# A change to a kernel

A Trainium2 kernel in raw Bass. Each change is traced through the code before it is run; then its result is given, and at the end why.

## The inputs

From the reference program:

~~~python
kernel_name = 'mk_perceiver_d1_seqx_r4_4cc269'
~~~

The reference program's inputs, by name, type and shape:

~~~text
x: float32 [8, 64, 512]
ctx_2048: float32 [8, 1601, 512]
L0_xattn_ln_w: float32 [512]
L0_xattn_ln_b: float32 [512]
L0_xattn_wq: float32 [2048, 512]
L0_xattn_wq_scale: float32 []
L0_xattn_q_in_scale: float32 [512]
L0_xattn_wqx: float32 [2048, 512]
L0_xattn_wqx_scale: float32 []
L0_xattn_qx_in_scale: float32 [512]
L0_xattn_wk: float32 [1024, 512]
L0_xattn_wk_scale: float32 []
L0_xattn_k_in_scale: float32 [512]
L0_xattn_wv: float32 [1024, 512]
L0_xattn_wv_scale: float32 []
L0_xattn_v_in_scale: float32 [512]
L0_xattn_w_kv_x: float32 [2048, 512]
L0_xattn_qln_w: float32 [128]
L0_xattn_qln_b: float32 [128]
L0_xattn_kln_w: float32 [128]
L0_xattn_kln_b: float32 [128]
L0_xattn_qxln_w: float32 [128]
L0_xattn_qxln_b: float32 [128]
L0_xattn_kxln_w: float32 [128]
L0_xattn_kxln_b: float32 [128]
L0_xattn_wproj: float32 [512, 4096]
L0_xattn_proj_w_scale: float32 []
L0_xattn_proj_in_scale: float32 []
L0_xattn_proj_smooth: float32 [4096]
L0_attn_w_qkv: float32 [512, 8192]
L0_attn_w_z: float32 [512, 4096]
L0_attn_w_b: float32 [512, 32]
L0_attn_w_a: float32 [512, 32]
L0_attn_conv_w: float32 [8192, 4]
L0_attn_dt_bias: float32 [32]
L0_attn_a_log: float32 [32]
L0_attn_norm_w: float32 [128]
L0_attn_w_out: float32 [4096, 512]
L0_ffn_gate_w: float32 [8, 512]
L0_ffn_w1: float32 [8, 1024, 512]
L0_ffn_w2: float32 [8, 512, 1024]
L0_ffn_w3: float32 [8, 1024, 512]
~~~

## The kernel

This version passes the check below. Parts that the changes do not touch are left out, as marked.

~~~python
import numpy as np
import concourse.bass as bass
from concourse import mybir
from contextlib import ExitStack
fp32 = mybir.dt.float32
f32r = mybir.dt.float32r
bf16 = mybir.dt.bfloat16
u16 = mybir.dt.uint16
ALU = mybir.AluOpType
ACT = mybir.ActivationFunctionType
AX = mybir.AxisListType
NB, SC, D = 8, 1601, 512
# ... lines 13 to 15 left out
       "smooth": 32, "conv": 64, "norm_w": 320}
NVEC = 321
ROW = {"dt_bias": 0, "a_log": 32, "wq": 64, "wqx": 65, "wk": 66, "wv": 67, "pin": 68, "pw": 69}
# ... lines 19 to 25 stand in the diff
    def __init__(self, sem):
        self.sem, self.n = sem, 0
    def __call__(self, instruction):
# ... lines 29 to 31 left out
class Again:
    def __init__(self, sem, base):
        self.sem, self.base = sem, base
    def at(self, n):
        return self.sem, self.base + n
def program(nc, x_in, vec_in, row_in, const_in, wattn_in, wk_in, wv_in, ctxt_in, ctxr_in, ctxn_in, wproj_in,
            wqkv_in, wz_in, wba_in, wout_in, gate_in, route_in, spare_in, moe_in, out):
    top = ExitStack()
    with top:
        def sem(name):
            return top.enter_context(nc.semaphore(name))
# ... lines 43 to 69 left out
        def bank(i, n=1):
            return ps[:, 512 * i:512 * (i + n)]
        def three(pe, dst, lh, ll, rh, rl, first, last):
            pe.matmul(dst, lh, rh, start=first, stop=False)
            pe.matmul(dst, lh, rl, start=False, stop=False)
            return pe.matmul(dst, ll, rh, start=False, stop=last)
        dv_step, ac_step, pe_step = sem("dv_step"), sem("ac_step"), sem("pe_step")
# ... lines 77 to 83 stand in the diff
        whf = sb12("whf", [128, 4096], f32r)
        wlf = sb12("wlf", [128, 4096], f32r)
        wv, wkh, wkl = (z.rearrange("p (c n) -> p c n", c=4) for z in (wvf[:, :], whf[:, :], wlf[:, :]))
# ... lines 87 to 122 left out
        def s1_sp(sp):
            sp.dma_start(x0[:, :, :], x_in.rearrange("(t p) d -> p t d", p=128)).then_inc(d_x, 16)
            sp.dma_start(vec[:, :], vec_in[:, 0:65]).then_inc(d_vec, 16)
            sp.dma_start(row[:, :], row_in[:, 0:70]).then_inc(d_row, 16)
# ... lines 127 to 138 left out
        def layer_norm_dv(dv, n):
# ... lines 140 to 145 left out
            dv.tensor_scalar(nv[:, :, 0], mv[:, :, 0, 1], 1e-5, None, ALU.add).then_inc(ln_var, 1)
            dv.wait_ge(ln_rs, n + 1)
            for i in range(4):
                dv.tensor_scalar(x0[:, i, :], x0[:, i, :], mv[:, i, 0, 0:1], rs[:, i, 0:1],
                                 ALU.subtract, ALU.mult).then_inc(ln_done, 1)
# ... lines 151 to 156 left out
        def quantize_x_dv(dv, k, part, t):
# ... lines 158 to 166 left out
            dv.tensor_tensor(xq[:, k % 2, :, :], tq1[:, :, :], mb1[:, :, :], ALU.subtract).then_inc(quant_x, 1)
            return t
        def s1_dv(dv):
# ... lines 170 to 176 left out
            for c in range(4):
                dv.wait_ge(x_turned, c + 1)
                dv.tensor_scalar(lnT[:, c, :], bank(c), vec[:, c:c + 1], vec[:, 4 + c:5 + c],
                                 ALU.mult, ALU.add).then_inc(lnT_done, 1)
# ... lines 181 to 186 left out
            for j in range(12):
                s, b0 = j % 2, 4 * (j % 2)
                wsc = row[:, 64 + KIND[j]:65 + KIND[j]]
                if KIND[j] < 3:
# ... lines 191 to 202 left out
                    dv.tensor_scalar(nv1[:, s, :], nv1[:, s, :], 1e-5, None, ALU.add).then_inc(hn_var, 1)
# ... lines 204 to 225 left out
        def split_weight_ac(ac, j):
            s, kind = j % 2, KIND[j]
            ac.wait_ge(d_w[s], 16 * (j // 2 + 1))
            for c in range(4):
                t = cs(ac.activation(wraw[:, s, c, :], wraw[:, s, c, :], ACT.Copy,
                                     scale=vec[:, 8 + 4 * kind + c:9 + 4 * kind + c]))
# ... lines 232 to 234 left out
            ac.activation(wh[:, s, :, :], wraw[:, s, :, :], ACT.Copy).then_inc(w_high, 1)
        def s1_ac(ac):
# ... lines 237 to 243 left out
            for j in range(12):
# ... lines 245 to 247 left out
                if j + 1 >= 10 and j + 1 < 12:
                    g0, b1 = 4 * (j + 1 - 10), 4 * ((j + 1) % 2)
                    for i in range(4):
                        ac.wait_ge(proj, 4 * (j + 1) + i + 1)
                        ac.activation(vv[:, i, g0:g0 + 4, :], bank(b1 + i).rearrange("p (g d) -> p g d", g=4), ACT.Copy,
                                      scale=row[:, 67:68]).then_inc(vv_out, 1)
# ... lines 254 to 281 left out
        def split_weight_po(po, j):
            s = j % 2
            po.wait_ge(w_high, j + 1)
            po.tensor_tensor(wl[:, s, :, :], wraw[:, s, :, :], wh[:, s, :, :].bitcast(fp32),
                             ALU.subtract).then_inc(w_split, 1)
# ... lines 287 to 424 left out
        def self_max_dv(dv, i):
# ... lines 426 to 432 left out
            dv.tensor_tensor(pm[:, s, :, :].rearrange("p (g b) t -> p g b t", g=8), S,
                             am_.unsqueeze(3).to_broadcast([128, 8, 2, 64]), ALU.subtract).then_inc(self_sub, 1)
# ... lines 435 to 443 left out
        def split_ctxt_dv(dv, n):
            w = TILES[n % 13][1]
            dv.wait_ge(ct_high, n + 1)
            dv.tensor_tensor(ctl[:, n % 2, :, 0:w], ctr[:, n % 3, :, 0:w], cth[:, n % 2, :, 0:w].bitcast(fp32),
                             ALU.subtract).then_inc(ct_low, 1)
        def split_ctxt_ac(ac, n):
# ... lines 450 to 453 left out
            ac.activation(cth[:, n % 2, :, 0:w], ctr[:, n % 3, :, 0:w], ACT.Copy).then_inc(ct_high, 1)
        def s1b_dv(dv):
# ... lines 456 to 458 left out
            for i in range(4):
# ... lines 460 to 466 left out
                dv.tensor_tensor(wkl[:, i, :], wv[:, i, :], wkh[:, i, :].bitcast(fp32), ALU.subtract).then_inc(wk_low, 1)
# ... lines 468 to 472 left out
        def self_exp_ac(ac, i):
            ac.wait_ge(self_sub, i + 1)
            ac.activation(pm[:, i % 2, :, :], pm[:, i % 2, :, :], ACT.Exp, scale=SCALE).then_inc(self_exp, 1)
        def s1b_ac(ac):
            self_exp_ac(ac, 0)
            for i in range(4):
# ... lines 479 to 483 left out
                ac.activation(pT[:, :, :].rearrange("p g i -> p (g i)"), bank(4, 2), ACT.Copy).then_inc(self_pT, 1)
# ... lines 485 to 487 left out
                ac.activation(co[:, 0, :], bank(4, 2), ACT.Copy).then_inc(self_co[0], 1)
                if i == 0:
                    ac.wait_ge(d_wv, 16)
                ac.activation(wkh[:, i, :], wv[:, i, :], ACT.Copy).then_inc(wk_high, 1)
# ... lines 492 to 495 left out
        kn_ac, kn_dv, k_turned, k_out = sem("kn_ac"), sem("kn_dv"), sem("k_turned"), sem("k_out")
        scored, neg_max, p_exp, p_turned = sem("scored"), sem("neg_max"), sem("p_exp"), sem("p_turned")
# ... lines 498 to 508 left out
        def qb_load(sp, b):
            if b > 0:
                sp.wait_ge(scored, 16 * b)
# ... lines 512 to 516 left out
        def s3_sp(sp):
# ... lines 518 to 523 left out
            for k in range(4):
                rows = min(512, 128 * NBLK - 512 * k)
                sp.dma_start(xs_d[512 * k:512 * k + rows, 0:512], x_in[0:rows, :]).then_inc(d_x0, 16)
            sp.dma_start(xs_d[:, 512:ROWW], spare_in).then_inc(d_x0, 16)
# ... lines 528 to 581 left out
        def kx_turn_pe(pe, n):
# ... lines 583 to 587 left out
            for p in range(2):
# ... lines 589 to 592 left out
                else:
                    pe.wait_ge(k_out, 2 * (n - 1) + p + 1)
                for g in range(4):
                    f = pe.transpose(bank(4 + p)[:, 128 * g:128 * g + w], src[0:w, 4 * p + g, :], ident[0:w, 0:w])
                f.then_inc(k_turned, 1)
        def score_pe(pe, b, g, w):
# ... lines 599 to 609 left out
            if g == 0:
                pe.wait_ge(k_out, 2 * (13 * b + min(4 * w + 3, 12)) + 2)
            o, width = 512 * w, min(512, SC - 512 * w)
            f = pe.matmul(ps[:, o:o + width], qb[:, g, :], kf[:, g, o:o + width], start=True, stop=True)
            if w >= 2:
                f.then_inc(scored, 1)
        def p_turn_pe(pe, b, g, parts):
            m, s = 8 * b + g, g % 2
            for w in parts:
# ... lines 619 to 624 left out
                else:
                    pe.wait_ge(k_out, 2 * (13 * b + 12) + w + 1)
# ... lines 627 to 697 left out
        def kx_stats_dv(dv, n):
# ... lines 699 to 708 left out
            dv.tensor_scalar(nv[0:w, s, :], mv[0:w, s, :, 1], 1e-5, None, ALU.add).then_inc(kx_var, 1)
        def kn_free(eng, n):
            b, i = divmod(n, 13)
            if i == 0 and b > 0:
                eng.wait_ge(k_turned, 2 * (n - 13) + 2)
            elif i == 1 and b > 0:
                eng.wait_ge(k_turned, 2 * (n - 2) + 2)
                eng.wait_ge(p_turned, 32 * b - 4)
            elif i > 1:
                eng.wait_ge(k_turned, 2 * (n - 1) + 2)
# ... lines 719 to 731 left out
        def split_ctxn_dv(dv, n):
# ... lines 733 to 735 left out
            dv.tensor_tensor(cnl[0:w, i, :], cnr[0:w, n % 2, :], cnh[0:w, i, :].bitcast(fp32),
                             ALU.subtract).then_inc(cn_low, 1)
        def softmax_dv(dv, b, g):
            m, s = 8 * b + g, g % 2
            dv.wait_ge(scored, 2 * m + 2)
# ... lines 741 to 747 left out
        def p_low_dv(dv, b, g, parts):
            m = 8 * b + g
            for w in parts:
# ... lines 751 to 754 left out
                dv.tensor_tensor(ptl[0:n, 4 * w:4 * w + q, :], src, pth[0:n, 4 * w:4 * w + q, :].bitcast(fp32),
                                 ALU.subtract).then_inc(p_low, 1)
        def s3_dv(dv):
# ... lines 758 to 765 left out
            for b in range(NB):
# ... lines 767 to 778 left out
                dv.wait_ge(scored, 16 * b + 1)
                dv.tensor_reduce(mx[:, 0:1], ps[:, 0:1536], AX.X, ALU.max)
                dv.wait_ge(scored, 16 * b + 2)
# ... lines 782 to 807 left out
        def kx_norm_ac(ac, n):
# ... lines 809 to 814 left out
            for g in range(4):
                f = ac.activation(dst[0:w, g, :], src[:, 128 * g:128 * g + 128], ACT.Identity,
                                  scale=rs[0:w, s, g:g + 1], bias=nmr[0:w, s, g:g + 1])
            f.then_inc(kn_ac, 1)
        def k_out_ac(ac, n):
# ... lines 820 to 823 left out
            for p in range(2):
                ac.wait_ge(k_turned, 2 * n + p + 1)
                ac.activation(kf[:, 4 * p:4 * p + 4, o:o + w], bank(4 + p).rearrange("p (g t) -> p g t", g=4)[:, :, 0:w],
                              ACT.Identity, scale=vec[:, 30:31], bias=vec[:, 31:32]).then_inc(k_out, 1)
        def split_ctxn_ac(ac, n):
# ... lines 829 to 833 left out
            ac.activation(cnh[0:w, i, :], cnr[0:w, n % 2, :], ACT.Copy).then_inc(cn_high, 1)
        def p_exp_ac(ac, b, g):
            m, s = 8 * b + g, g % 2
            ac.wait_ge(neg_max, m + 1)
            if g == 0:
                ac.wait_ge(k_turned, 2 * (13 * b + 12) + 2)
# ... lines 840 to 845 left out
        def p_high_ac(ac, b, g, parts):
            m = 8 * b + g
            for w in parts:
# ... lines 849 to 854 left out
                ac.activation(pth[0:n, 4 * w:4 * w + q, :], src, ACT.Copy).then_inc(p_high, 1)
        def pcT_ac(ac, m):
# ... lines 857 to 859 left out
            ac.activation(pcT[:, :, :].rearrange("p c i -> p (c i)"), bank(7), ACT.Copy).then_inc(pcT_out, 1)
        def xo_ac(ac, m):
# ... lines 862 to 865 left out
            ac.activation(xo[:, s, :], bank(7)[:, 0:128], ACT.Copy).then_inc(xo_out, 1)
# ... lines 867 to 946 left out
        def s4_ac(ac):
            for j in range(8):
# ... lines 949 to 957 left out
                ac.activation(pwh[:, j % 2, :, :], pw[:, j % 3, :, :], ACT.Copy).then_inc(pw_high, 1)
        def s4_po(po):
            for j in range(8):
                po.wait_ge(pw_high, j + 1)
                po.tensor_tensor(pwl[:, j % 2, :, :], pw[:, j % 3, :, :], pwh[:, j % 2, :, :].bitcast(fp32),
                                 ALU.subtract).then_inc(pw_split, 1)
# ... lines 964 to 981 left out
        def res_first_dv(dv, i, t):
# ... lines 983 to 987 left out
            dv.tensor_scalar(nv[:, i, 0:1], mv[:, i, 0, 1:2], 1e-5, None, ALU.add).then_inc(res_var, 1)
        def res_second_dv(dv, n, i, xn):
            dv.wait_ge(res_rs, 4 * n + i + 1)
            dv.tensor_scalar(xn[:, i, :], x[:, i, :], mv[:, i, 0, 0:1], rs[:, i, 0:1],
                             ALU.subtract, ALU.mult).then_inc(res_norm, 1)
# ... lines 993 to 1005 left out
        def halves_ac(ac, n, xh):
            for c in range(4):
                ac.wait_ge(res_turned, 4 * n + (4 if c == 0 else c + 1))
                ac.activation(xh[:, c, :], bank(c), ACT.Copy).then_inc(half_high, 1)
        def halves_dv(dv, n, xh, xl):
            for c in range(4):
                dv.wait_ge(half_high, 4 * n + c + 1)
                dv.tensor_tensor(xl[:, c, :], bank(c), xh[:, c, :].bitcast(fp32), ALU.subtract).then_inc(half_low, 1)
        xn4 = ca[:, 2, :, :]
        def s4_dv(dv):
            for j in range(8):
# ... lines 1017 to 1023 left out
                dv.tensor_tensor(cq[:, j % 2, :, :], tq3[:, :, :], mb3[:, :, :], ALU.subtract).then_inc(cat_q, 1)
# ... lines 1025 to 1071 left out
        sq_out, sq_sum, vb_out = sem("sq_out"), sem("sq_sum"), sem("vb_out")
# ... lines 1073 to 1094 left out
        def qkv_split_ac(ac, c):
# ... lines 1096 to 1098 left out
            ac.activation(wqh[:, c % 4, :, :], wr[:, c % 3, :, :], ACT.Copy).then_inc(qkv_high, 1)
        def s5_ac(ac):
            halves_ac(ac, 0, xh)
            ac.wait_ge(d_wba, 16)
            ac.activation(wbah[:, :, :], wba[:, :, :], ACT.Copy).then_inc(wba_high, 1)
            ac.wait_ge(ba_done, 1)
            ac.activation(baT[0:64, :], bank(4)[0:64, :], ACT.Copy).then_inc(baT_out, 1)
            ba = bank(3)[:, 0:256].rearrange("p (i h) -> p i h", i=4)
            ac.wait_ge(ba_turned, 1)
            ac.activation(u0[:, :, :], ba[:, :, 0:32], ACT.Exp, scale=-1.0).then_inc(gate_exp, 1)
# ... lines 1109 to 1116 left out
            for c in range(67):
# ... lines 1118 to 1123 left out
                if c >= 3 and c - 3 < 32:
                    k = c - 3
                    ac.wait_ge(cv_turned, k + 1)
                    if k >= 2:
                        ac.wait_ge(sq_sum, k - 1)
                    ac.activation(sq[:, k % 2, :], bank(6 + k % 2), ACT.Square).then_inc(sq_out, 1)
                if c == 37:
                    ac.wait_ge(sq_sum, 32)
# ... lines 1132 to 1136 left out
                    ac.activation(gT[:, 1, :], bank(5)[:, 128:256], ACT.Copy).then_inc(gT_out, 1)
                if c < 64:
# ... lines 1139 to 1143 left out
                    ac.activation(cv[:, c % 6, :], bank(c % 3), ACT.Copy, scale=cw[:, 4 * c + 3:4 * c + 4]).then_inc(tap0, 1)
        def s5_po(po):
            for c in range(64):
                po.wait_ge(qkv_high, c + 1)
                po.tensor_tensor(wql[:, c % 4, :, :], wr[:, c % 3, :, :], wqh[:, c % 4, :, :].bitcast(fp32),
                                 ALU.subtract).then_inc(qkv_split, 1)
        def s5_pe(pe):
# ... lines 1151 to 1161 left out
            for c in range(67):
                if c >= 3:
# ... lines 1164 to 1170 left out
                    elif k - 2 < 32:
                        pe.wait_ge(sq_out, k - 1)
                    else:
                        pe.wait_ge(vb_out, k - 2 - 32 + 1)
# ... lines 1175 to 1189 left out
        def s5_dv(dv):
            halves_dv(dv, 0, xh, xl)
            dv.wait_ge(wba_high, 1)
            dv.tensor_tensor(wbal[:, :, :], wba[:, :, :], wbah[:, :, :].bitcast(fp32), ALU.subtract).then_inc(wba_low, 1)
# ... lines 1194 to 1198 left out
            dv.tensor_tensor(u1[:, :, :], ba[:, :, 32:64], row[:, 0:32].unsqueeze(1).to_broadcast([128, 4, 32]),
                             ALU.add).then_inc(gate_add, 1)
# ... lines 1201 to 1209 left out
            for c in range(67):
                if c >= 3:
                    k = c - 3
                    w = k % 2
                    if k < 32:
                        dv.wait_ge(sq_out, k + 1)
                        dv.tensor_reduce(ssq[:, k, :], sq[:, w, :].rearrange("p (i d) -> p i d", i=4), AX.X, ALU.add).then_inc(sq_sum, 1)
                    else:
# ... lines 1218 to 1220 left out
                        dv.tensor_tensor(vb[:, :, k - 32, :], bank(6 + w).rearrange("p (i d) -> p i d", i=4),
                                         beta[:, :, k - 32:k - 31].to_broadcast([128, 4, 128]), ALU.mult).then_inc(vb_out, 1)
# ... lines 1223 to 1328 left out
        def s6_sp(sp):
            sp.wait_ge(d_gt, 16)
            sp.wait_ge(vb_out, 32)
# ... lines 1332 to 1360 left out
        def s6_pe(pe):
# ... lines 1362 to 1364 left out
            pe.wait_ge(vb_out, 32)
# ... lines 1366 to 1409 left out
        def s6_po(po):
            for step, i, k in delta_order():
                if step == "build":
# ... lines 1413 to 1415 left out
                    po.tensor_tensor(g, g, negm.unsqueeze(1).to_broadcast([128, 4, 128]), ALU.add).then_inc(g_masked.sem, 1)
                    po.wait_ge(*kqs_out.at(n + 1))
                    po.tensor_tensor(pair(b), pair(b), kq_of(n, 0), ALU.mult).then_inc(b_scaled.sem, 1)
        def s6_ac(ac):
# ... lines 1420 to 1422 left out
            ac.wait_ge(vb_out, 32)
            for step, i, k in delta_order():
# ... lines 1425 to 1450 left out
                elif step == "apply0":
                    for a in range(2):
# ... lines 1453 to 1456 left out
                        ac.activation(wa[:, a, :], bank(4 + 2 * a), ACT.Copy).then_inc(apA_out.sem, 1)
                elif step == "apply1":
                    for a in range(2):
                        ac.wait_ge(*apC.at(8 * i + 2 * k + a + 1))
                        ac.activation(wa[:, a, :], bank(4 + 2 * a), ACT.Copy).then_inc(apC_out.sem, 1)
        def s6_dv(dv):
# ... lines 1463 to 1466 left out
            for step, i, k in delta_order():
# ... lines 1468 to 1500 left out
                elif step == "apply1":
                    for a in range(2):
                        lot = 2 * k + a
                        dv.wait_ge(*apB.at(8 * i + lot + 1))
                        dv.tensor_tensor(wa[:, a, :], bank(5 + 2 * a), vb[:, i, 4 * lot:4 * lot + 4, :].rearrange("p h d -> p (h d)"),
                                         ALU.add).then_inc(apB_out.sem, 1)
# ... lines 1507 to 1530 left out
        d_zr, d_or, z_high = Again(d_co[1], 64), Again(d_qx[0], 64), Again(self_s, 4)
        z_low, o_high, o_low = Again(self_sub, 4), Again(self_exp, 4), Again(self_p, 4)
        sqr_out, sqr_sum, ms_out = Again(self_turned, 4), Again(self_pT, 4), Again(self_o, 8)
        rms_out, gate_done, sz_out = Again(wk_high, 4), Again(wk_low, 4), Again(kx_done, 104)
        og_out, og_turned, ot_high = Again(kx_var, 104), Again(kx_rs, 104), Again(kx_nm, 104)
        ot_low, out_done = Again(kn_ac, 104), Again(kn_dv, 104)
        def z_load(sp, j):
            if j > 0:
                sp.wait_ge(*z_low.at(j))
            sp.dma_start(zr[:, :, :], wz_in[j]).then_inc(d_zr.sem, 16)
            if j > 0:
                sp.wait_ge(*o_low.at(j))
            sp.dma_start(orw[:, :, :], wout_in[4 * j:4 * j + 4].rearrange("c p n -> p c n")).then_inc(d_or.sem, 16)
# ... lines 1544 to 1550 stand in the diff
            ac.wait_ge(*d_zr.at(16 * (j + 1)))
            if j >= 2:
                ac.wait_ge(*gate_done.at(4 * j - 4))
            ac.activation(zh[:, s, :, :], zr[:, :, :], ACT.Copy).then_inc(z_high.sem, 1)
# ... lines 1555 to 1557 left out
            ac.activation(oh[:, s, :, :], orw[:, :, :], ACT.Copy).then_inc(o_high.sem, 1)
        def split_z_dv(dv, j):
            s = j % 2
            dv.wait_ge(*z_high.at(j + 1))
            dv.tensor_tensor(zl[:, s, :, :], zr[:, :, :], zh[:, s, :, :].bitcast(fp32), ALU.subtract).then_inc(z_low.sem, 1)
        def split_o_po(po, j):
            s = j % 2
            po.wait_ge(*o_high.at(j + 1))
            po.tensor_tensor(ol[:, s, :, :], orw[:, :, :], oh[:, s, :, :].bitcast(fp32), ALU.subtract).then_inc(o_low.sem, 1)
# ... lines 1567 to 1571 left out
        def head_mean_dv(dv, n):
# ... lines 1573 to 1576 left out
            dv.tensor_reduce(ms[:, s, :], sqr[:, s, :].rearrange("p (h d) -> p h d", h=4), AX.X, ALU.add).then_inc(sqr_sum.sem, 1)
            dv.wait_ge(*sqr_sum.at(n + 1))
            dv.tensor_scalar(ms[:, s, :], ms[:, s, :], 1.0 / 128.0, 1e-6, ALU.mult, ALU.add).then_inc(ms_out.sem, 1)
# ... lines 1580 to 1615 left out
        def s7_ac(ac):
# ... lines 1617 to 1620 left out
            for n in range(33):
# ... lines 1622 to 1630 left out
                if n >= 1:
# ... lines 1632 to 1635 left out
                    ac.activation(oth[:, k % 2, :], bank(6 + k % 2), ACT.Copy, scale=vec[:, 64:65]).then_inc(ot_high.sem, 1)
# ... lines 1637 to 1645 left out
        def s7_dv(dv):
# ... lines 1647 to 1650 left out
            for n in range(33):
# ... lines 1652 to 1665 left out
                if n >= 1:
                    k = n - 1
                    dv.wait_ge(*ot_high.at(k + 1))
                    dv.scalar_tensor_tensor(otl[:, k % 2, :], bank(6 + k % 2), vec[:, 64:65], oth[:, k % 2, :].bitcast(fp32),
                                            ALU.mult, ALU.subtract).then_inc(ot_low.sem, 1)
            for i in range(4):
                dv.wait_ge(*out_done.at(29 + i))
                t = vs(dv.tensor_tensor(x[:, i, :], bank(i), x[:, i, :], ALU.add))
                res_first_dv(dv, i, t)
                if i == 0:
                    dv.wait_ge(*gate_done.at(32))
# ... lines 1677 to 1683 stand in the diff
        xn = xn8[:, :, 0:512]
        mr = sb8("mr", [128, RAW, 2048])
        mh = sb8("mh", [128, 6, 2048], f32r)
        ml = sb8("ml", [128, 6, 2048], f32r)
        yh, yl = (z[:, 5, :].rearrange("p (c t) -> p c t", c=4) for z in (mh, ml))
        xs = sb8("xs", [128, 2, ROWW])
        xTh = sb8("xTh", [128, 2, 4, 128], f32r)
        xTl = sb8("xTl", [128, 2, 4, 128], f32r)
        sl = sb8("sl", [128, 2, 512])
# ... lines 1693 to 1707 stand in the diff
        sel2 = sb8("sel2", [128, 4, 2, 8])
        nblk = sb8("nblk", [128, 8])
        base = sb8("base", [128, 8])
# ... lines 1711 to 1713 left out
        posi = sb8("posi", [128, 4, 2], mybir.dt.int32)
        cmpj = sb8("cmpj", [128, NBLK, 8])
        ebf = sb8("ebf", [128, NBLK])
        ebi = sb8("ebi", [128, NBLK], mybir.dt.int32)
        wf = sb8("wf", [128, 4, 8])
        wsum = sb8("wsum", [128, 4])
# ... lines 1720 to 1741 stand in the diff
        def chunk_consumed(eng, q):
# ... lines 1743 to 1753 stand in the diff
            if j >= 2:
                sp.wait_ge(*xs_turned.at(j - 1))
                sp.wait_ge(*row_kept.at(j - 1))
            sp.dma_start(xs[:, j % 2, :], xs_d[128 * j:128 * j + 128, :]).then_inc(d_xs[j % 2], 16)
# ... lines 1758 to 1775 stand in the diff
                    chunk_low(sp, q - RAW)
                sp.dma_start(mr[:, q % RAW, :], moe_in[bass.ds(expert[j] * 6 + (3 * (u % 2) + k), 1), :, :].rearrange("a p n -> (a p) n")
# ... lines 1778 to 1786 stand in the diff
                po.wait_ge(d_acc, 16 * j)
            po.indirect_dma_start(out, bass.IndirectOffsetOnAxis(ap=token[:, j:j + 1], axis=0), yo[:, j % 2, :], None,
                                  bounds_check=511, oob_is_err=False, compute_op=ALU.add).then_inc(d_acc, 16)
        def s8_po(po):
            po.wait_ge(*pos_out.at(1))
            po.wait_ge(*tagged.at(2))
            po.wait_ge(res_norm, 8)
            po.wait_ge(d_x0, 80)
            for i in range(4):
# ... lines 1796 to 1807 stand in the diff
            j, s = u // 2, u % 2
            q = SLOT[u, k]
            chunk_low(pe, q)
# ... lines 1811 to 1817 left out
            for c in range(4):
                f = three(pe, bank(2 * s + k), xTh[:, j % 2, c, :], xTl[:, j % 2, c, :],
                          mh[:, q % 6, 512 * c:512 * c + 512], ml[:, q % 6, 512 * c:512 * c + 512], c == 0, c == 3)
# ... lines 1821 to 1828 left out
        def xs_turn_pe(pe, j):
            pe.wait_ge(d_xs[j % 2], 16 * (j // 2 + 1))
# ... lines 1831 to 1835 left out
        def down_pe(pe, u):
# ... lines 1837 to 1840 left out
            if s == 0 and j > 0:
                pe.wait_ge(*y_out.at(j))
# ... lines 1843 to 1845 left out
            f.then_inc(down_done.sem, 1)
        def s8_pe(pe):
# ... lines 1848 to 1857 left out
            pe.wait_ge(d_rt, 16)
            pe.matmul(bank(5)[:, 64:96], rt[:, 0:128], sel[:, :, :].rearrange("p i k -> p (i k)"), start=True, stop=False)
            pe.matmul(bank(5)[:, 64:96], rt[:, 128:256], before[:, :, :].rearrange("p i k -> p (i k)"), start=False, stop=True)
            pe.matmul(bank(5)[:, 96:104], rt[:, 128:256], total[:, :], start=True, stop=True).then_inc(ranked.sem, 1)
# ... lines 1862 to 1873 left out
        def chunk_high_ac(ac, q):
            ac.wait_ge(d_mr[q % RAW], 16 * (q // RAW + 1))
# ... lines 1876 to 1879 left out
            ac.activation(mh[:, q % 6, :], mr[:, q % RAW, :], ACT.Copy).then_inc(mo_high.sem, 1)
# ... lines 1881 to 1885 left out
        def h_high_ac(ac, u):
            ac.wait_ge(*h_turned.at(u + 1))
            if u >= 2:
                ac.wait_ge(*down_done.at(u - 1))
            ac.activation(hh[:, u % 2, :, :].rearrange("p c t -> p (c t)"), bank(4 + u % 2), ACT.Copy).then_inc(h_high.sem, 1)
        def xT_high_ac(ac, j):
            ac.wait_ge(*xs_turned.at(j + 1))
# ... lines 1893 to 1898 stand in the diff
            ac.activation(gwh[:, :, :], gw[:, :, :], ACT.Copy).then_inc(gw_high.sem, 1)
            ac.activation(warm[:, :], gw[:, 0, :], ACT.Exp)
            ac.wait_ge(*lg_done.at(1))
            ac.activation(lgT[0:8, :], bank(4)[0:8, :], ACT.Copy).then_inc(lgT_out.sem, 1)
            ac.wait_ge(*lg_sub.at(1))
            ac.activation(pb[:, :, :], pb[:, :, :], ACT.Exp).then_inc(lg_exp.sem, 1)
            ac.activation(warm[:, :], gw[:, 0, :], ACT.Silu)
# ... lines 1906 to 1915 stand in the diff
                for q in range(3 * u + 2, 3 * u + 5):
# ... lines 1917 to 1925 stand in the diff
                             hh[:, u % 2, :, :].rearrange("p c t -> p (c t)").bitcast(fp32), ALU.subtract).then_inc(h_low.sem, 1)
        def h_mul_dv(dv, u):
            dv.wait_ge(*h_silu.at(u + 1))
            dv.wait_ge(*up3_done.at(u + 1))
            dv.tensor_tensor(sl[:, u % 2, :], bank(2 * (u % 2) + 1), sl[:, u % 2, :], ALU.mult).then_inc(h_mul.sem, 1)
        def xT_low_dv(dv, j):
# ... lines 1932 to 1949 stand in the diff
            dv.wait_ge(*gw_high.at(1))
            dv.tensor_tensor(gwl[:, :, :], gw[:, :, :], gwh[:, :, :].bitcast(fp32), ALU.subtract).then_inc(gw_low.sem, 1)
            lg = bank(5)[:, 0:32].rearrange("p (i k) -> p i k", i=4)
            dv.wait_ge(*lg_turned.at(1))
            t = vs(dv.tensor_reduce(m8[:, :], lg, AX.X, ALU.max))
            dv.wait_ge(dv_step, t)
            dv.tensor_tensor(pb[:, :, :], lg, over8(m8[:, :]), ALU.subtract).then_inc(lg_sub.sem, 1)
            dv.wait_ge(*lg_exp.at(1))
            t = vs(dv.tensor_reduce(wsum[:, :], pb[:, :, :], AX.X, ALU.add))
# ... lines 1959 to 1963 left out
            dv.wait_ge(d_later, 16)
# ... lines 1965 to 1979 left out
            for i in range(4):
                dv.wait_ge(dv_step, t_none if i == 0 else t)
                nxt = before[:, i + 1, :] if i < 3 else total[:, :]
                f = dv.tensor_tensor(nxt, before[:, i, :], sel[:, i, :], ALU.add)
# ... lines 1984 to 1986 left out
            for k in range(2):
                vs(dv.tensor_scalar(sel2[:, :, k, :], cnt[:, :, :], float(k), None, ALU.is_equal))
            t = vs(dv.tensor_tensor(wf[:, :, :], pb[:, :, :], sel[:, :, :], ALU.mult))
            dv.wait_ge(dv_step, t)
            t = vs(dv.tensor_reduce(wsum[:, :], wf[:, :, :], AX.X, ALU.add))
            dv.wait_ge(dv_step, t)
            t = vs(dv.reciprocal(wsum[:, :], wsum[:, :]))
            dv.wait_ge(d_rt, 16)
            dv.tensor_copy(xn8[:, :, 520].bitcast(mybir.dt.int32), rt[:, 260:264]).then_inc(tagged.sem, 1)
            dv.wait_ge(dv_step, t)
            dv.tensor_tensor(xn8[:, :, 512:520], wf[:, :, :], over8(wsum[:, :]), ALU.mult).then_inc(tagged.sem, 1)
            dv.wait_ge(*ranked.at(1))
            rank = bank(5)[:, 64:96].rearrange("p (i k) -> p i k", i=4)
            t = vs(dv.tensor_tensor(cmp0[:, 0, :, 0:4], bank(5)[:, 96:104].unsqueeze(2).to_broadcast([128, 8, 4]),
                                    rt[:, 256:260].unsqueeze(1).to_broadcast([128, 8, 4]), ALU.is_gt))
            dv.wait_ge(dv_step, t)
            t = vs(dv.tensor_reduce(nblk[:, :], cmp0[:, 0, :, 0:4], AX.X, ALU.add))
            dv.wait_ge(dv_step, t)
            t = vs(dv.tensor_tensor(cmp1[:, 0, :, :], nblk[:, :].unsqueeze(1).to_broadcast([128, 8, 8]), later[:, :, :], ALU.mult))
            dv.wait_ge(dv_step, t)
            t = vs(dv.tensor_reduce(base[:, :], cmp1[:, 0, :, :], AX.X, ALU.add))
            dv.wait_ge(dv_step, t)
            t = vs(dv.scalar_tensor_tensor(slot[:, :, :], base[:, :].unsqueeze(1).to_broadcast([128, 4, 8]), 128.0, rank,
                                           ALU.mult, ALU.add))
            t_end = vs(dv.tensor_tensor(nblk[:, :], base[:, :], nblk[:, :], ALU.add))
            dv.wait_ge(dv_step, t)
            t = vs(dv.tensor_tensor(pick[:, :, :, :], slot[:, :, :].unsqueeze(2).to_broadcast([128, 4, 2, 8]),
                                    sel2[:, :, :, :], ALU.mult))
            dv.wait_ge(dv_step, t)
            t = vs(dv.tensor_reduce(posf[:, :, :], pick[:, :, :, :], AX.X, ALU.add))
# ... lines 2017 to 2019 left out
            t = vs(dv.tensor_tensor(cmpj[:, :, :], nblk[:, :].unsqueeze(1).to_broadcast([128, NBLK, 8]),
                                    rt[:, 272:272 + NBLK].unsqueeze(2).to_broadcast([128, NBLK, 8]), ALU.is_le))
            dv.wait_ge(dv_step, t)
# ... lines 2023 to 2052 stand in the diff
            s1_sp(sp)
            s1b_sp(sp)
            s3_sp(sp)
# ... lines 2056 to 2105 left out
def layout(inputs):
    a = {k: np.asarray(v) for k, v in inputs.items()}
    X = {k[9:]: v for k, v in a.items() if k.startswith("L0_xattn_")}
# ... lines 2109 to 2117 left out
    row = np.concatenate([A["dt_bias"], A["a_log"]] + [X[k].reshape(1) for k in (
        "wq_scale", "wqx_scale", "wk_scale", "wv_scale", "proj_in_scale", "proj_w_scale")] +
        [np.tril(np.ones((8, 8), np.float32), -1).reshape(64)])
    row = np.broadcast_to(row, (128, NROW))
    k, i = np.arange(128)[:, None], np.arange(128)[None, :]
    upper = (k // 64 == i // 64) & (k <= i)
    const = np.stack([np.eye(128), upper, np.where(upper, 0.0, NEG)], axis=1).astype(np.float32)
    wattn = np.concatenate([X["wq"], X["wqx"], X["wk"], X["wv"]]).reshape(12, 512, 4, 128).transpose(0, 3, 2, 1)
    kvt = X["w_kv_x"].T.reshape(4, 128, 2, 1024).transpose(2, 1, 0, 3)
# ... lines 2127 to 2129 left out
    up = [M[n].reshape(8, 2, 512, 4, 128).transpose(0, 1, 4, 3, 2) for n in ("w1", "w3")]
    down = M["w2"].reshape(8, 512, 2, 4, 128).transpose(0, 2, 4, 3, 1)
    route = np.concatenate([(k < i), np.ones((128, 128)), np.tile(128.0 * np.arange(4), (128, 1)),
# ... lines 2133 to 2139 stand in the diff
        "wproj": X["wproj"].T.reshape(32, 128, 512),
        "wqkv": A["w_qkv"].reshape(4, 128, 64, 128).transpose(2, 1, 0, 3),
        "wz": A["w_z"].reshape(4, 128, 8, 512).transpose(2, 1, 0, 3),
        "wba": np.concatenate([A["w_b"], A["w_a"]], axis=1).reshape(4, 128, 64).transpose(1, 0, 2),
# ... lines 2144 to 2146 left out
        "moe": np.stack(up + [down], axis=2).reshape(48, 128, 2048),
# ... lines 2148 to 2162 left out
~~~

## The check

Each version is built for the chip and then run in the instruction-level simulator with its race detector on. The run must end, and the outputs must be finite and agree with the reference within bounds. A version can fail by a data race, a semaphore race, a deadlock, NaN or inf, wrong values, a read of memory that it has not written, or a refusal by the build. The simulator fills memory that was never written with NaN and refuses most reads of bytes that still belong to an earlier tile. The race detector takes semaphore waits and drains, with what follows from them, as order. Queue order serves between TensorE's matmuls and transposes, except in the row-tile case below; on another engine it does not order a compute instruction's write after an earlier compute instruction's read, whatever the distance. It also counts as data races, when nothing orders them, two engines on one PSUM bank and 32-partition quadrant, reads included; two matmuls from different row tiles of one tiling mode into one bank and quadrant; and two Pool instructions in which different Q7 cores both read or both write the same 16 partitions, the cores being counted from each operand's start partition. A wait on an engine's compute instruction covers its earlier compute instructions. Most reads of SBUF or PSUM bytes last written under another tensor's name are refused, padding included.

## Change 1, to the kernel above

~~~diff
--- before.py
+++ after.py
@@ -19,7 +19,7 @@
 NROW = 134
 KIND = (0, 0, 0, 0, 1, 1, 1, 1, 2, 2, 3, 3)
 NBLK = 15
-ROWW = 521
+ROWW = 528
 TILES = [(128 * i, 128) for i in range(12)] + [(1536, 65)]
 SCALE = 1.0 / float(np.sqrt(128.0))
 class Steps:
@@ -77,7 +77,7 @@
         vs, cs, ts = Steps(dv_step), Steps(ac_step), Steps(pe_step)
         d_x, d_vec, d_row, d_cst = sem("d_x"), sem("d_vec"), sem("d_row"), sem("d_cst")
         consts_set = sem("consts_set")
-        d_x0 = sem("d_x0")
+        d_x0, d_gw, d_later, d_rt = sem("d_x0"), sem("d_gw"), sem("d_later"), sem("d_rt")
         s12 = ExitStack()
         sb12 = stack_sb(s12)
         wvf = sb12("wvf", [128, 4096])
@@ -1544,7 +1544,11 @@
         def s7_sp(sp):
             sp.wait_ge(*apD_out.at(32))
             sp.wait_ge(*d_xt.at(256))
-            for j in range(8):
+            z_load(sp, 0)
+            sp.dma_start(gw[:, :, :], gate_in).then_inc(d_gw, 16)
+            sp.dma_start(later[:, :, :], row_in[:, 70:134].rearrange("p (j k) -> p j k", j=8)).then_inc(d_later, 16)
+            sp.dma_start(rt[:, :], route_in).then_inc(d_rt, 16)
+            for j in range(1, 8):
                 z_load(sp, j)
         def split_z_ac(ac, j):
             s = j % 2
@@ -1677,7 +1681,7 @@
                 else:
                     res_second_dv(dv, 1, i - 1, xn)
             res_second_dv(dv, 1, 3, xn)
-        RAW = 5
+        RAW = 6
         s8 = ExitStack()
         sb8 = stack_sb(s8)
         xn8 = sb8("xn8", [128, 4, ROWW])
@@ -1693,15 +1697,12 @@
         hh = sb8("hh", [128, 2, 4, 128], f32r)
         hl = sb8("hl", [128, 2, 4, 128], f32r)
         yo = sb8("yo", [128, 2, 512])
-        rt = sb8("rt", [128, 272 + NBLK])
-        gw = sb8("gw", [128, 4, 8])
         lgT = sb8("lgT", [128, 512])
         gwh = sb8("gwh", [128, 4, 8], f32r)
         gwl = sb8("gwl", [128, 4, 8], f32r)
         pb = sb8("pb", [128, 4, 8])
         m8 = sb8("m8", [128, 4])
         cnt = sb8("cnt", [128, 4, 8])
-        later = sb8("later", [128, 8, 8])
         cmp0 = sb8("cmp0", [128, 4, 8, 8])
         cmp1 = sb8("cmp1", [128, 4, 8, 8])
         sel = sb8("sel", [128, 4, 8])
@@ -1720,22 +1721,25 @@
         before = sb8("before", [128, 4, 8])
         total = sb8("total", [128, 8])
         mine8 = sb8("mine8", [128, NBLK, 8])
-        wmul = sb8("wmul", [128, 2, 8])
+        wmul = sb8("wmul", [128, NBLK, 8])
         wrow = sb8("wrow", [128, NBLK])
         token = sb8("token", [128, NBLK], mybir.dt.int32)
         warm = sb8("warm", [128, 8])
+        rt = sb8("rt", [128, 272 + NBLK])
+        gw = sb8("gw", [128, 4, 8])
+        later = sb8("later", [128, 8, 8])
         s8.close()
-        d_gw, d_later, d_rt, d_out = sem("d_gw"), sem("d_later"), sem("d_rt"), sem("d_out")
+        d_out = sem("d_out")
         d_mr, d_xs, d_sorted, d_acc = sems("d_mr", RAW), sems("d_xs", 2), sem("d_sorted"), sem("d_acc")
         gw_high, gw_low, lg_done = Again(pc_turned, 64), Again(pcT_out, 64), Again(xo_done, 64)
         lgT_out, lg_turned, lg_sub, lg_exp = Again(xo_out, 64), Again(cat_y, 8), Again(cat_q, 8), Again(pw_high, 8)
         sel_out, ranked, pos_out, eb_out = Again(pw_split, 8), Again(attn_out, 4), Again(pw_used, 7), Again(wba_high, 1)
-        mo_high, up_low, down_low = Again(k_turned, 208), Again(k_out, 208), Again(scored, 128)
+        mo_high, mo_low, mine_out = Again(k_turned, 208), Again(k_out, 208), Again(scored, 128)
         up1_done, up3_done, down_done = Again(neg_max, 64), Again(p_exp, 64), Again(qkv_done, 64)
         h_silu, h_mul, h_turned = Again(p_turned, 256), Again(p_high, 256), Again(p_low, 256)
         h_high, h_low, y_out = Again(pv_done, 64), Again(pc_out, 64), Again(qkv_split, 64)
         xs_turned, xT_high, xT_low, row_kept = Again(tap0, 64), Again(conv_out, 64), Again(silu_out, 64), Again(cv_turned, 64)
-        tagged = Again(sq_out, 32)
+        tagged, token_kept, wrow_out = Again(sq_out, 32), Again(sq_sum, 32), Again(vb_out, 32)
         NU = 2 * NBLK
         CHUNKS = [c for u in range(NU + 2) for c in ((u, 0), (u, 1), (u - 2, 2)) if 0 <= c[0] < NU]
         SLOT = {c: q for q, c in enumerate(CHUNKS)}
@@ -1743,11 +1747,7 @@
             u, k = CHUNKS[q]
             eng.wait_ge(*(up1_done, up3_done, down_done)[k].at(u + 1))
         def chunk_low(eng, q):
-            u, k = CHUNKS[q]
-            if k == 2:
-                eng.wait_ge(*down_low.at(u + 1))
-            else:
-                eng.wait_ge(*up_low.at(2 * u + k + 1))
+            eng.wait_ge(*mo_low.at(q + 1))
         def xs_load(sp, j):
             if j == 0:
                 sp.wait_ge(d_sorted, 128)
@@ -1758,18 +1758,17 @@
         def s8_sp(sp):
             sp.wait_ge(res_turned, 8)
             sp.dma_start(out.rearrange("(t p) d -> p t d", p=128), x[:, :, :]).then_inc(d_out, 16)
-            sp.dma_start(gw[:, :, :], gate_in).then_inc(d_gw, 16)
-            sp.dma_start(later[:, :, :], row_in[:, 70:134].rearrange("p (j k) -> p j k", j=8)).then_inc(d_later, 16)
-            sp.dma_start(rt[:, :], route_in).then_inc(d_rt, 16)
             sp.wait_ge(*eb_out.at(1))
             expert = {}
             for q, (u, k) in enumerate(CHUNKS):
                 j = u // 2
                 if j not in expert:
                     expert[j] = sp.value_load(ebi[0:1, j:j + 1], min_val=0, max_val=7)
+                if q == 2:
+                    xs_load(sp, 0)
+                    xs_load(sp, 1)
                 if q == RAW:
-                    for j0 in range(3):
-                        xs_load(sp, j0)
+                    xs_load(sp, 2)
                 if k == 0 and u % 2 == 0 and u >= 4 and u // 2 + 1 < NBLK:
                     xs_load(sp, u // 2 + 1)
                 if q >= RAW:
@@ -1778,9 +1777,13 @@
                              ).then_inc(d_mr[q % RAW], 16)
             sp.wait_ge(d_out, 16)
             sp.wait_ge(d_acc, 16 * NBLK)
+        def row_keep_po(po, j):
+            po.wait_ge(d_xs[j % 2], 16 * (j // 2 + 1))
+            po.tensor_copy(token[:, j:j + 1], xs[:, j % 2, 520:521].bitcast(mybir.dt.int32)).then_inc(token_kept.sem, 1)
+            po.tensor_tensor(wmul[:, j, :], xs[:, j % 2, 512:520], mine8[:, j, :], ALU.mult).then_inc(row_kept.sem, 1)
         def row_add(po, j):
             po.wait_ge(*y_out.at(j + 1))
-            po.wait_ge(*row_kept.at(j + 1))
+            po.wait_ge(*token_kept.at(j + 1))
             if j == 0:
                 po.wait_ge(d_out, 16)
             else:
@@ -1796,12 +1799,11 @@
                 for k in range(2):
                     po.indirect_dma_start(xs_d[:, :], bass.IndirectOffsetOnAxis(ap=posi[:, i, k:k + 1], axis=0),
                                           xn8[:, i, :], None).then_inc(d_sorted, 16)
-            for u in range(NU):
-                q = SLOT[u, 2]
-                po.wait_ge(*mo_high.at(q + 1))
-                po.tensor_tensor(ml[:, q % 6, :], mr[:, q % RAW, :], mh[:, q % 6, :].bitcast(fp32), ALU.subtract).then_inc(down_low.sem, 1)
-                if u % 2 == 1 and u >= 5:
-                    row_add(po, (u - 5) // 2)
+            po.wait_ge(*mine_out.at(1))
+            for j in range(NBLK):
+                row_keep_po(po, j)
+                if j >= 2:
+                    row_add(po, j - 2)
             for j in range(NBLK - 2, NBLK):
                 row_add(po, j)
         def up_pe(pe, u, k):
@@ -1893,6 +1895,12 @@
             if j >= 2:
                 ac.wait_ge(*up3_done.at(2 * j - 2))
             ac.activation(xTh[:, j % 2, :, :].rearrange("p c t -> p (c t)"), bank(7), ACT.Copy).then_inc(xT_high.sem, 1)
+        def y_out_ac(ac, j):
+            ac.wait_ge(*wrow_out.at(j + 1))
+            ac.wait_ge(*down_done.at(2 * j + 2))
+            if j >= 2:
+                ac.wait_ge(d_acc, 16 * (j - 1))
+            ac.activation(yo[:, j % 2, :], bank(6), ACT.Copy, scale=wrow[:, j:j + 1]).then_inc(y_out.sem, 1)
         def s8_ac(ac):
             halves_ac(ac, 1, yh)
             ac.wait_ge(d_gw, 16)
@@ -1906,10 +1914,12 @@
             for q in range(2):
                 chunk_high_ac(ac, q)
             xT_high_ac(ac, 0)
-            for u in range(NU + 1):
+            for u in range(NU + 3):
+                if u % 2 == 0 and u >= 4:
+                    y_out_ac(ac, u // 2 - 2)
                 if u < NU:
                     h_silu_ac(ac, u)
-                if u >= 1:
+                if 1 <= u <= NU:
                     h_high_ac(ac, u - 1)
                 if u % 2 == 0 and u // 2 + 1 < NBLK:
                     xT_high_ac(ac, u // 2 + 1)
@@ -1917,9 +1927,9 @@
                     if q < 3 * NU:
                         chunk_high_ac(ac, q)
         def chunk_low_dv(dv, q):
-            if q >= 0 and q < 3 * NU and CHUNKS[q][1] < 2:
+            if q < 3 * NU:
                 dv.wait_ge(*mo_high.at(q + 1))
-                dv.tensor_tensor(ml[:, q % 6, :], mr[:, q % RAW, :], mh[:, q % 6, :].bitcast(fp32), ALU.subtract).then_inc(up_low.sem, 1)
+                dv.tensor_tensor(ml[:, q % 6, :], mr[:, q % RAW, :], mh[:, q % 6, :].bitcast(fp32), ALU.subtract).then_inc(mo_low.sem, 1)
         def h_low_dv(dv, u):
             dv.wait_ge(*h_high.at(u + 1))
             dv.tensor_tensor(hl[:, u % 2, :, :].rearrange("p c t -> p (c t)"), bank(4 + u % 2),
@@ -1932,18 +1942,6 @@
             dv.wait_ge(*xT_high.at(j + 1))
             dv.tensor_tensor(xTl[:, j % 2, :, :].rearrange("p c t -> p (c t)"), bank(7),
                              xTh[:, j % 2, :, :].rearrange("p c t -> p (c t)").bitcast(fp32), ALU.subtract).then_inc(xT_low.sem, 1)
-        def row_keep_dv(dv, j):
-            dv.wait_ge(d_xs[j % 2], 16 * (j // 2 + 1))
-            vs(dv.tensor_copy(token[:, j:j + 1], xs[:, j % 2, 520:521].bitcast(mybir.dt.int32)))
-            t = vs(dv.tensor_tensor(wmul[:, j % 2, :], xs[:, j % 2, 512:520], mine8[:, j, :], ALU.mult))
-            dv.wait_ge(dv_step, t)
-            dv.tensor_reduce(wrow[:, j:j + 1], wmul[:, j % 2, :], AX.X, ALU.add).then_inc(row_kept.sem, 1)
-        def y_out_dv(dv, j):
-            dv.wait_ge(*row_kept.at(j + 1))
-            dv.wait_ge(*down_done.at(2 * j + 2))
-            if j >= 2:
-                dv.wait_ge(d_acc, 16 * (j - 1))
-            dv.tensor_scalar(yo[:, j % 2, :], bank(6), wrow[:, j:j + 1], None, ALU.mult).then_inc(y_out.sem, 1)
         def over8(a):
             return a.unsqueeze(2).to_broadcast([128, 4, 8])
         def route_dv(dv):
@@ -2023,30 +2021,29 @@
             t = vs(dv.tensor_reduce(ebf[:, :], cmpj[:, :, :], AX.X, ALU.add))
             dv.wait_ge(dv_step, t)
             dv.tensor_scalar(ebi[:, :], ebf[:, :], 7.0, None, ALU.min).then_inc(eb_out.sem, 1)
-            return vs(dv.tensor_tensor(mine8[:, :, :], ebf[:, :].unsqueeze(2).to_broadcast([128, NBLK, 8]),
-                                       rt[:, 264:272].unsqueeze(1).to_broadcast([128, NBLK, 8]), ALU.is_equal))
+            dv.tensor_tensor(mine8[:, :, :], ebf[:, :].unsqueeze(2).to_broadcast([128, NBLK, 8]),
+                             rt[:, 264:272].unsqueeze(1).to_broadcast([128, NBLK, 8]), ALU.is_equal).then_inc(mine_out.sem, 1)
+        def row_weight_dv(dv, j):
+            dv.wait_ge(*row_kept.at(j + 1))
+            dv.tensor_reduce(wrow[:, j:j + 1], wmul[:, j, :], AX.X, ALU.add).then_inc(wrow_out.sem, 1)
         def s8_dv(dv):
             halves_dv(dv, 1, yh, yl)
-            t_mine = route_dv(dv)
+            route_dv(dv)
             for q in range(2):
                 chunk_low_dv(dv, q)
-            dv.wait_ge(dv_step, t_mine)
             xT_low_dv(dv, 0)
-            row_keep_dv(dv, 0)
             for u in range(NU + 2):
-                if u % 2 == 0 and u >= 4:
-                    y_out_dv(dv, u // 2 - 2)
                 if 1 <= u <= NU:
                     h_low_dv(dv, u - 1)
                 if u % 2 == 0 and u // 2 + 1 < NBLK:
                     xT_low_dv(dv, u // 2 + 1)
-                    row_keep_dv(dv, u // 2 + 1)
+                if u % 2 == 1 and u < NU:
+                    row_weight_dv(dv, u // 2)
                 chunk_low_dv(dv, 3 * u + 2)
                 if u < NU:
                     h_mul_dv(dv, u)
                 chunk_low_dv(dv, 3 * u + 3)
                 chunk_low_dv(dv, 3 * u + 4)
-            y_out_dv(dv, NBLK - 1)
         block = top.enter_context(nc.Block())
         @block.sync
         def _(sp):
@@ -2133,7 +2130,7 @@
                             np.arange(512).reshape(4, 128).T, np.tile(np.arange(8), (128, 1)),
                             np.tile(np.arange(NBLK), (128, 1))], axis=1).astype(np.float32)
     spare = np.concatenate([np.zeros((128 * NBLK, 8), np.float32),
-                            np.full((128 * NBLK, 1), 1 << 20, np.int32).view(np.float32)], axis=1)
+                            np.full((128 * NBLK, 8), 1 << 20, np.int32).view(np.float32)], axis=1)
     return {
         "x": a["x"].reshape(512, 512), "vec": vec, "row": row, "const": const, "wattn": wattn,
         "wk": kvt[0], "wv": kvt[1], "ctxt": ctxt, "ctxr": ctxr, "ctxn": ctx,
~~~

### Trace

1. The hunks in order.
 - `ROWW` goes from 521 to 528. It sets the widths of `xn8`, `xs`, `xs_d` and the spare columns.
 - `d_gw`, `d_later` and `d_rt` are created earlier. The loads of `gw`, `later` and `rt` move to `s7_sp`, after `z_load(sp, 0)`.
 - `RAW` goes from 5 to 6, so `mr` and `d_mr` have six slots.
 - `rt`, `gw` and `later` move to the end of the s8 stack. `wmul` becomes `[128, NBLK, 8]`.
 - The names `mo_low`, `mine_out`, `token_kept` and `wrow_out` replace `up_low` and `down_low`. `chunk_low` waits on `mo_low`.
 - `s8_sp` issues `xs_load` 0 and 1 at q = 2, and 2 at q = 6.
 - Pool drops its weight split and gains `row_keep_po`. `row_add` waits on `token_kept`.
 - ScalarE gains `y_out_ac` on bank 6 and its loop runs to `NU + 3`.
 - VectorE splits every chunk, loses `row_keep_dv` and `y_out_dv`, and gains `row_weight_dv`.
 - `spare` gets 8 + 8 columns.

2. `ROWW`, destination side. `xs_d[:, 512:ROWW]` is 16 columns and `spare` is now 8 + 8 = 16, so the DRAM prefill matches. The four x copies fill 0:512. `xs_d` is therefore fully written before the scatter, and `po.wait_ge(d_x0, 80)` counts 4 + 1 DMAs = 80.

3. `ROWW`, source side. Who writes `xn8` columns 0 to 527? `xn = xn8[:, :, 0:512]` is filled by `res_second_dv` through `xn[:, i, :]`. `xn8[:, :, 512:520]` is written by the weight multiply and `xn8[:, :, 520]` by the token copy, one column. That is 512 + 8 + 1 = 521 columns, exactly the old width. Columns 521 to 527, 28 bytes per row, get no write. The reader is `po.indirect_dma_start(xs_d[:, :], ..., xn8[:, i, :], None)`, which takes the whole row: 528 elements, 2112 bytes.
 Could an omitted line fill the tail? Those lines were in the earlier version, where `xn8` ended at 520; no added line of the diff writes `xn8`, and both `tagged` increments belong to the two writes just named. At i = 0, k = 0 the DMA reads seven unwritten floats in each partition. `xn8` is the first s8 tensor, in a stack that reuses space, so the bytes are either fresh or last written under an older name. Either is a refused or unwritten read. That no later instruction uses columns 521 to 527 of `xs` does not help, since padding counts.

4. Space. `mr` grows by 8192 bytes, `wmul` by 416, `xn8` by 112 and `xs` by 56, in all 8776. The printed s8 buffers: three of 49152 = 147456, `xn8` 8448, `xs` 4224, and six of 4096 = 24576, giving 184704, plus about 9 KiB of small tensors. The tensors outside the stack are left out, so the full total cannot be formed. Against the 208 KiB the Trainium skill gives as usable on its SBUF page, the printed part leaves room of about 19000 bytes.

5. Early `gw`, `later`, `rt`. They lie at the end of the stack, about 190 KB above its base. Do they overlap live s7 buffers? The s7 allocations are left out, so this cannot be settled here. `s7_sp` first waits `apD_out` 32 and `d_xt` 256. Consumers still wait `d_gw`, `d_later` and `d_rt` at 16.

6. Chunk ring. From `CHUNKS`, q = 0..3 hold (0,0), (0,1), (1,0), (1,1), and from u = 2 the slots are 3u-2, 3u-1, 3u. VectorE splits q = 0, 1 first, then 3u+2, 3u+3, 3u+4 from u = 0: 2, 3, 4, then 5, 6, 7, ending at 89 by the bound 3·NU = 90. Increment number q + 1 is therefore chunk q, which matches `mo_low.at(q + 1)`. `SP` reloads slot q % 6 after `chunk_low(sp, q - RAW)`, so both readers, ScalarE (before `mo_high`) and VectorE, are done. At q = 6 it waits for the split of chunk 0.

7. xs ring. `xs_load` 2 waits `row_kept.at(1)` and `xs_turned.at(1)`. `row_keep_po(0)` needs `mine_out` and the first load, both already available. `row_kept` follows the token copy on Pool, so its wait covers both reads of `xs`. For a middle trip j = 7, Pool does `row_keep_po(7)` after `row_add(4)`, which needs `y_out` of block 4. ScalarE gives that at u = 12, before VectorE asks for `row_kept.at(8)` at u = 15. No cycle appears in the printed lines.

8. `y_out_ac(j)` at u = 2j + 4 waits `down_done.at(2j + 2)`. Its down chunk (2j+1, 2) has slot 6j + 9, raised by ScalarE at u = 2j + 2 and split by VectorE at the same u. `h_high` of unit 2j + 1 also comes at u = 2j + 2. The last block, j = 14, comes at u = 32, the loop's last trip. `wrow_out` of block 14 comes at VectorE u = 29. `yo` reuse is held by `d_acc` 16(j - 1), meaning `row_add(j - 2)` has landed. `down_pe` waits `y_out.at(j)` before rewriting bank 6. The ring closes. ScalarE reads PSUM legally.

9. Pool operands. `token`, `xs`, `mine8` and `wmul` are in SBUF over all 128 partitions, so each Q7 core keeps its own 16. `wmul` has its own row per j, so no reuse exists. `row_weight_dv` waits `row_kept.at(j + 1)` before reading.

10. Semaphore bases. `mine_out` is `scored` from 128 and `mo_low` is `k_out` from 208. `token_kept` starts at 32 on `sq_sum` and `wrow_out` at 32 on `vb_out`. Earlier waits such as `vb_out` 32 are met long before the s8 increments, behind the chain through `res_norm`, so their thresholds are not filled by the new ones.

11. Weighing. The rings, counts and new engine assignments close; space and the s7 overlap stay unresolved in omitted lines. The certain fault is step 3: on every schedule the first scatter DMA reads columns 521 to 527 of `xn8`, which nothing writes under that name. It comes ahead of the expert loop. The forecast is a refused read of unwritten or stale bytes.

Verdict before the run: it reads memory that it has not written, or goes out of bounds (chance of passing: 6 in 100).

### Result

The version read memory that it had not written, or went out of bounds.

~~~text
RuntimeError: Attempt to read data for sbuf tensor xn8 (id: 110) accessed memory that's potentially conflicting with
  - xh (line 46, 
~~~

## Trying a fix

Step 3 found it: the refused tensor xn8 is the scatter's source, and the potentially conflicting xh is the older name it foresaw over columns 521 to 527. The message is cut after xh's line 46. Widening the existing token copy fills the tail before tagged reaches 2.

~~~diff
--- before.py
+++ after.py
@@ -1991,5 +1991,6 @@
             t = vs(dv.reciprocal(wsum[:, :], wsum[:, :]))
             dv.wait_ge(d_rt, 16)
-            dv.tensor_copy(xn8[:, :, 520].bitcast(mybir.dt.int32), rt[:, 260:264]).then_inc(tagged.sem, 1)
+            dv.tensor_copy(xn8[:, :, 520:528].bitcast(mybir.dt.int32),
+                           rt[:, 260:264].unsqueeze(2).to_broadcast([128, 4, 8])).then_inc(tagged.sem, 1)
             dv.wait_ge(dv_step, t)
             dv.tensor_tensor(xn8[:, :, 512:520], wf[:, :, :], over8(wsum[:, :]), ALU.mult).then_inc(tagged.sem, 1)
~~~

Columns 0:512, 512:520 and 520:528 now cover the whole row of 528, and Pool already waits tagged 2 before the scatter. The token stays in column 520, the only one of the eight read later. Counts and space are unchanged. The remaining risk is a fault hidden behind this one. That risk is moderate. Chance of passing: 77 in 100.

The patched version passed the check.

The run confirms that defining the tail ends the refused read, and that the early loads and the space pass the check; the patched version was not run on a chip. The patch cures the read, adds no wait and gives up no part of the change. "the only one of the eight read later" is false: the scatter and `xs_load` move all eight, and the token copy on Pool takes column 520 alone.

## Why change 1 failed

The deciding rule is the check's own: most reads of SBUF or PSUM bytes last written under another tensor's name are refused, padding included. Before the change, `ROWW = 521` protected the scatter by ending the row at the token.

A chip would likely be unharmed (not run): the stale words travel to `xs_d` and `xs`, but the printed compute readers take only `xs[:, j % 2, 512:520]` and `520:521`, and the x columns end at 512. Only the checker objects.

The trace in hindsight. The forecast was right. Step 3 decided it, by counting 521 written columns against 528 read; it left fresh or older-name bytes open, and the message settles that.

Step 6 is false in one place: "from u = 2 the slots are 3u-2, 3u-1, 3u" holds only to u = 29. At u = 30 and 31 `CHUNKS` adds one chunk each, slots 88 and 89.

Step 8 is false for the last block on the slot of its down chunk and on when it is split: (29, 2) has slot 89, while "slot 6j + 9" gives 93 at j = 14. The chunk is raised and split at u = 29, not at u = 2j + 2 = 30. Neither affects the finding.

Steps 4 and 5 rested on omitted lines. The patched version keeps that layout and passes, which settles space and overlap for the check.

To carry over. When a row-width constant grows, count the columns that each producer writes in every buffer of that width, the on-chip source as well as the DRAM prefill, against whole-row reads such as an indirect DMA.
